# Tail of the last image: full-array matmuls for its 1x1 and output products, scaling of A moved to the Vector engine, final block computed and stored in two halves

A Trainium2 kernel in raw Bass, reviewed for correctness before it was run.

## The reference

~~~python
import numpy as np
import jax
import jax.numpy as jnp
def _softmax(x, axis=-1):
    return jax.nn.softmax(x, axis=axis)
def _gelu(x):
    return jax.nn.gelu(x, approximate=True)
def _silu(x):
    return jax.nn.silu(x)
def _sigmoid(x):
    return jax.nn.sigmoid(x)
def _layernorm(x, axis=-1, eps=1e-5):
    m = jnp.mean(x, axis=axis, keepdims=True)
    v = jnp.var(x, axis=axis, keepdims=True)
    return (x - m) / jnp.sqrt(v + eps)
def _scatter_add(tgt, idx, src, axis=0):
    return tgt.at[idx].add(src)
def _segment_sum(src, seg, n):
    return jax.ops.segment_sum(src, seg, n)
kernel_name = 'mk_conv_seq_d1_conv_nchw128_aab832'
def setup_inputs(seed: int = 0):
    np.random.seed(seed)
    _w = jnp.asarray
    def _rec_inputs():
        import jax
        import jax.numpy as jnp
        _gk = jax.random.key(seed)
        x = -0.0002928 + 1 * jax.random.normal(jax.random.fold_in(_gk, 1), (8, 128, 64, 64), jnp.float32)
        return x
    x = _rec_inputs()
    def _L0_conv_setup():
        import math
        import jax, jax.numpy as jnp
        import numpy as np
        def _unfold(x, kh, kw, dh, dw, ph, pw):
            n, c, h, w = x.shape
            xp = jnp.pad(x, ((0, 0), (0, 0), (ph, ph), (pw, pw)))
            patches = jnp.stack([xp[:, :, i * dh:i * dh + h, j * dw:j * dw + w] for i in range(kh) for j in range(kw)], axis=2)
            return patches
        key = jax.random.key(seed)
        k1, k2, k3, k4 = jax.random.split(key, 4)
        n, c, h, w = (8, 128, 64, 64)
        x = jax.random.normal(k1, (n, c, h, w), dtype=jnp.float32)
        p1_w = 0.1 * jax.random.normal(k2, (1, c, h, 1), dtype=jnp.float32)
        p7_w = jax.random.normal(k3, (c, c), dtype=jnp.float32) / np.sqrt(c)
        p10_w = jax.random.normal(k4, (c * 21, c // 4), dtype=jnp.float32) / np.sqrt(c // 4)
        return {'x': x, 'p1_w': p1_w, 'p7_w': p7_w, 'p10_w': p10_w}
    _L0_conv_all = _L0_conv_setup()
    _L0_conv_in = {k: v for k, v in _L0_conv_all.items() if k in ('p1_w', 'p7_w', 'p10_w', )}
    del _L0_conv_all
    return {
        "x": x,
        "L0_conv_p1_w": _L0_conv_in["p1_w"],
        "L0_conv_p7_w": _L0_conv_in["p7_w"],
        "L0_conv_p10_w": _L0_conv_in["p10_w"],
    }
def reference(x, L0_conv_p1_w, L0_conv_p7_w, L0_conv_p10_w):
    import jax
    import jax.numpy as jnp
    def _L0_conv_ref(x, p1_w, p7_w, p10_w):
        import math
        import jax, jax.numpy as jnp
        import numpy as np
        def _unfold(x, kh, kw, dh, dw, ph, pw):
            n, c, h, w = x.shape
            xp = jnp.pad(x, ((0, 0), (0, 0), (ph, ph), (pw, pw)))
            patches = jnp.stack([xp[:, :, i * dh:i * dh + h, j * dw:j * dw + w] for i in range(kh) for j in range(kw)], axis=2)
            return patches
        n, c, h, w = x.shape
        g = 4
        t1 = p1_w * x
        t2 = x + t1
        t4 = jax.nn.relu(x)
        t5 = _unfold(x, 3, 7, 1, 1, 1, 3)
        t7 = jnp.einsum('oc,nchw->nohw', p7_w, t4)
        t8 = _unfold(t7, 1, 5, 1, 3, 0, 6)
        t9 = x[:, :, None] - t8
        xg = t2.reshape(n, g, c // g, h, w)
        wg = p10_w.reshape(g, c * 21 // g, c // g)
        t10 = jnp.einsum('ngihw,goi->ngohw', xg, wg).reshape(n, c * 21, h, w)
        t1f = t1.reshape(n, c, h * w)
        t5f = t5.reshape(n, c * 21, h * w)
        t11 = jnp.einsum('nck,nmk->ncm', t1f, t5f) / math.sqrt(h * w)
        t12 = t9.mean(2)
        t13 = jnp.einsum('ncm,nmk->nck', t11, t10.reshape(n, c * 21, h * w))
        t13 = t13.reshape(n, c, h, w) / math.sqrt(c * 21)
        return jnp.maximum(t13, t12)
    def _gn(v, G=32, eps=1e-5):
        B_, C_, H_, W_ = v.shape
        g = v.reshape(B_, G, C_ // G, H_, W_)
        m = jnp.mean(g, axis=(2, 3, 4), keepdims=True)
        s = jnp.var(g, axis=(2, 3, 4), keepdims=True)
        return ((g - m) / jnp.sqrt(s + eps)).reshape(v.shape)
    def _ln_c(v, eps=1e-6):
        m = jnp.mean(v, axis=1, keepdims=True)
        s = jnp.var(v, axis=1, keepdims=True)
        return (v - m) / jnp.sqrt(s + eps)
    def _ln_t(v, eps=1e-5):
        m = jnp.mean(v, axis=-1, keepdims=True)
        s = jnp.var(v, axis=-1, keepdims=True)
        return (v - m) / jnp.sqrt(s + eps)
    def _to_tokens(v):
        B_, C_, H_, W_ = v.shape
        return v.reshape(B_, C_, H_ * W_).transpose(0, 2, 1)
    def _from_tokens(t, like):
        B_, C_, H_, W_ = like.shape
        return t.transpose(0, 2, 1).reshape(B_, C_, H_, W_)
    x = _L0_conv_ref(x, L0_conv_p1_w, L0_conv_p7_w, L0_conv_p10_w)
    return x
_drawn_inputs = setup_inputs
def setup_inputs(seed=0):
    import zlib
    import numpy as np
    out = dict(_drawn_inputs(seed))
    spreads = {}
    factors = {}
    for name, (base, spread) in spreads.items():
        noise = np.random.default_rng([zlib.crc32(name.encode()), seed]).standard_normal(out[name].shape)
        drawn = base * np.exp(spread * noise) if base else spread * noise
        out[name] = jnp.asarray(drawn.astype(out[name].dtype))
    for name, factor in factors.items():
        out[name] = (out[name] * factor).astype(out[name].dtype)
    return out
~~~

## The kernel before

This version passed the check below.

~~~python
from contextlib import ExitStack
import concourse.bass as bass
from concourse import mybir
P = 128
N_IMG, C, H, W = 8, 128, 64, 64
GROUPS = 4
CG = C // GROUPS
KH, KW = 3, 7
TAPS = KH * KW
PIX = H * W
HALF = 512
QUARTER = 2 * HALF
ROWS_F = 16
PHASES = 4
BLOCKS = 16
BLOCKS_PAD = 19
BLOCKS_IN = 17
PAIRS = 32
TILE = 64
SMALL_TILE = 32
WCOLS = 3 * TILE + SMALL_TILE
SETS = 3
RB_W = W + 12
PS_W = W + 6
LO = 6
SCALE = 1.0 / ((H * W) ** 0.5 * (C * TAPS) ** 0.5)
FIFTH = -1.0 / 5.0
LAST = N_IMG - 1
UNITS = N_IMG * GROUPS
SMALL = 16 * 3
WARM = 4
F32 = mybir.dt.float32
ALU = mybir.AluOpType
ACT = mybir.ActivationFunctionType
FRONT, BACK = range(2)
U_0, U_2, U_1, U_3 = (FRONT, 0), (FRONT, 1), (BACK, 1), (BACK, 2)
V_0, V_2, V_1, V_3 = range(4)
ORDER_OF = {V_0: FRONT, V_2: FRONT, V_1: BACK, V_3: BACK}
PHASES_OF = {(0, FRONT): (1, 2, 3, 4), (0, BACK): (3, 4, 1, 2), (1, FRONT): (2, 1, 4, 3), (1, BACK): (4, 3, 2, 1)}
DENSE = {True: ((0, 1), (0, 2), (1, 2)), False: ((1, 1), (1, 2), (0, 1))}
SINGLE = {4: (0, 0), 3: (1, 2), 2: (2, 1), 1: (3, 3)}
def low_phases(order, half):
    return (order == FRONT) == (half == 0)
def conv_seq_kernel(nc, x_nat, x_pix, x_conv, p1, p1T, p7T, w_tiles, out):
    with ExitStack() as ctx:
        def sb(name, shape):
            return ctx.enter_context(nc.sbuf_tensor(name, shape, F32))
        def bank(name):
            return ctx.enter_context(nc.psum_tensor(name, [P, HALF], F32))
        def sem(name):
            return ctx.enter_context(nc.semaphore(name))
        u_planes = sb("u_planes", [P, GROUPS, 2, KH, WCOLS])
        xw = sb("xw", [P, 3, 2, 2, BLOCKS_IN, PAIRS + 1])
        v_planes = sb("v_planes", [P, 3, 4, BLOCKS_PAD, PAIRS])
        q_sb = sb("q_sb", [P, HALF])
        xn = sb("xn", [P, 4, QUARTER])
        relu_pad = sb("relu_pad", [P, 2, ROWS_F, RB_W])
        pair_sum = sb("pair_sum", [P, ROWS_F, PS_W])
        box = sb("box", [P, 4, QUARTER])
        base = sb("base", [P, 8, HALF])
        t2 = sb("t2", [P, 8, HALF])
        t1T = sb("t1T", [P, 2, BLOCKS, C])
        yT = sb("yT", [P, 2, BLOCKS, C])
        p1T_sb = sb("p1T_sb", [P, 2, C])
        p1_sb = sb("p1_sb", [P, H])
        p1_plus = sb("p1_plus", [P, H])
        p7_sb = sb("p7_sb", [P, P])
        p7_fifth = sb("p7_fifth", [P, P])
        aT = sb("aT", [P, 2, P])
        ps_y = [[bank(f"ps_y{s}{e}") for e in range(2)] for s in range(SETS)]
        ps_p7 = bank("ps_p7")
        ps_t13 = bank("ps_t13")
        early_p7 = {1: ps_t13, 3: ps_y[0][1]}
        tail_p7 = {1: ps_y[2][0], 3: ps_y[2][1], 4: ps_y[0][1], 5: ps_y[2][0], 6: ps_t13}
        tail_t13 = [ps_y[0][0], ps_y[1][1], ps_y[2][1], ps_y[0][1], ps_y[2][0], ps_y[1][0], ps_t13, ps_p7]
        def p7_bank(n, h):
            if n == 0:
                return early_p7.get(h, ps_p7)
            return tail_p7.get(h, ps_p7) if n == LAST else ps_p7
        def t13_bank(n, h):
            if n == LAST:
                return tail_t13[h]
            return ps_y[0][0] if (n, h) == (LAST - 1, 7) else ps_t13
        def a_bank(n):
            return ps_y[(GROUPS * (n + 1) + 2) % SETS][0]
        w_loaded = [sem(f"w_loaded{g}") for g in range(GROUPS)]
        small_loaded = sem("small_loaded")
        xw_loaded = [[sem(f"xw_loaded{b}{order}") for order in range(2)] for b in range(3)]
        xn_loaded = [sem(f"xn_loaded{f}") for f in range(4)]
        xp_loaded = [sem(f"xp_loaded{q}") for q in range(4)]
        zeroed = sem("zeroed")
        edges_zeroed = sem("edges_zeroed")
        p1_plus_ready = sem("p1_plus_ready")
        p7_scaled = sem("p7_scaled")
        p7_bank_set = sem("p7_bank_set")
        u_steps = sem("u_steps")
        u_later = sem("u_later")
        v_ready = sem("v_ready")
        early_ready = sem("early_ready")
        pq_half = sem("pq_half")
        pq_done = sem("pq_done")
        q_copied = sem("q_copied")
        seeded = sem("seeded")
        m_half = sem("m_half")
        dense_done = sem("dense_done")
        m_done = sem("m_done")
        y_turned = sem("y_turned")
        t1_ready = sem("t1_ready")
        a_done = sem("a_done")
        aT_ready = sem("aT_ready")
        relu_ready = sem("relu_ready")
        box_steps = sem("box_steps")
        x_seeded = sem("x_seeded")
        item_half = sem("item_half")
        p7_done = sem("p7_done")
        base_ready = sem("base_ready")
        t2_ready = sem("t2_ready")
        t13_done = sem("t13_done")
        out_ready = sem("out_ready")
        stored = [sem(f"stored{h}") for h in range(8)]
        U_STEPS = 3
        BOX_STEPS = 3
        def inner(b, planes):
            return v_planes[:, b, planes, 1:1 + BLOCKS_IN, :]
        def wait(eng, s, value):
            if value > 0:
                eng.wait_ge(s, value)
        block = ctx.enter_context(nc.Block())
        @block.sync
        def _(sp):
            def load_weights(g):
                sp.dma_start(u_planes[:, g], w_tiles[g]).then_inc(w_loaded[g], 16)
            def load_group(u):
                if u >= UNITS:
                    return
                wait(sp, v_ready, 3 * (u - 3) + 3)
                for order in range(2):
                    sp.dma_start(xw[:, u % 3, order], x_conv[u // GROUPS, u % GROUPS, order]).then_inc(
                        xw_loaded[u % 3][order], 16)
            def load_natural(n, f):
                wait(sp, t2_ready, 8 * (n - 1) + 2 * f + 2)
                wait(sp, base_ready, 8 * (n - 1) + 2 * f + 2)
                sp.dma_start(xn[:, f, :], x_nat[n, :, f, :]).then_inc(xn_loaded[f], 16)
            def load_pixels(n, parts_from=0, parts_to=4):
                wait(sp, a_done, n)
                for q in range(parts_from, parts_to):
                    e, j = q // 2, 8 * (q % 2)
                    sp.dma_start(t1T[:, e, j:j + 8, :], x_pix[n, :, e, j:j + 8, :]).then_inc(xp_loaded[q], 16)
            def store(n, h):
                if n < 0:
                    return
                sp.wait_ge(out_ready, 8 * n + h + 1)
                sp.dma_start(out[n, :, h * HALF:(h + 1) * HALF], base[:, h, :]).then_inc(stored[h], 16)
            load_weights(0)
            load_group(0)
            load_weights(1)
            load_group(1)
            load_weights(2)
            load_group(2)
            sp.dma_start(p1_sb[:], p1).then_inc(small_loaded, 16)
            sp.dma_start(p7_sb[:], p7T).then_inc(small_loaded, 16)
            sp.dma_start(p1T_sb[:], p1T).then_inc(small_loaded, 16)
            load_weights(3)
            load_natural(0, 0)
            load_group(3)
            load_pixels(0, 0, 2)
            load_group(4)
            load_pixels(0, 2, 4)
            load_natural(0, 1)
            load_natural(0, 2)
            load_group(5)
            load_natural(0, 3)
            load_group(6)
            for n in range(1, N_IMG):
                u = GROUPS * n
                load_group(u + 3)
                load_natural(n, 0)
                store(n - 2, 5)
                store(n - 2, 6)
                load_natural(n, 1)
                load_group(u + 4)
                store(n - 2, 7)
                load_pixels(n)
                load_natural(n, 2)
                store(n - 1, 0)
                load_group(u + 5)
                store(n - 1, 1)
                store(n - 1, 2)
                load_natural(n, 3)
                load_group(u + 6)
                store(n - 1, 3)
                store(n - 1, 4)
            for h in range(5, 8):
                store(LAST - 1, h)
            for h in range(8):
                store(LAST, h)
            for h in range(8):
                sp.wait_ge(stored[h], 16 * N_IMG)
        @block.gpsimd
        def _(pool):
            def t1_part(n, q):
                e, j = q // 4, 4 * (q % 4)
                pool.wait_ge(xp_loaded[q // 2], 16 * (n + 1))
                part = t1T[:, e, j:j + 4, :]
                nc.gpsimd.tensor_tensor(part, part, p1T_sb[:, e, :].unsqueeze(1).broadcast_to([P, 4, C]),
                                        ALU.mult).then_inc(t1_ready, 1)
            def weights(g):
                pool.wait_ge(w_loaded[g], 16)
                both = u_planes[:, g].rearrange("p o r c -> p (o r) c")
                nc.gpsimd.tensor_tensor(both[:, 2:4], both[:, 0:4:3], both[:, 2:6:3], ALU.add).then_inc(u_later, 1)
                pool.wait_ge(u_later, U_STEPS * (g - 2) + 1)
                nc.gpsimd.tensor_tensor(both[:, 4], both[:, 3], both[:, 4], ALU.add).then_inc(u_later, 1)
                nc.gpsimd.tensor_tensor(both[:, 1], both[:, 2], both[:, 1], ALU.subtract).then_inc(u_later, 1)
            nc.gpsimd.memset(v_planes[:, :, :, 0:BLOCKS_PAD:BLOCKS_PAD - 1, :], 0.0).then_inc(edges_zeroed, 1)
            pool.wait_ge(v_ready, 3)
            weights(2)
            pool.wait_ge(v_ready, 9)
            weights(3)
            pool.wait_ge(small_loaded, SMALL)
            nc.gpsimd.tensor_scalar_add(p1_plus[:], p1_sb[:], 1.0).then_inc(p1_plus_ready, 1)
            for q in range(4):
                pool.wait_ge(m_done, 2 + q // 2)
                t1_part(0, q)
            for n in range(1, N_IMG):
                for q in range(8):
                    pool.wait_ge(m_done, GROUPS * n + 1 + q // 2)
                    t1_part(n, q)
        @block.scalar
        def _(act):
            def copy(dst, src, scale=1.0):
                return nc.scalar.activation(dst, src, ACT.Copy, scale=scale)
            def copy_two(u):
                act.wait_ge(pq_done, u + 1)
                wait(act, seeded, 2 * u)
                copy(q_sb[:], ps_y[u % SETS][1][:], 0.5).then_inc(q_copied, 1)
            def relu(n, f):
                if n < 0:
                    return
                i = 4 * n + f
                act.wait_ge(xn_loaded[f], 16 * (n + 1))
                wait(act, box_steps, BOX_STEPS * (i - 1))
                nc.scalar.activation(relu_pad[:, i % 2, :, LO:LO + W],
                                     xn[:, f, :].rearrange("p (a b) -> p a b", b=W),
                                     ACT.Relu).then_inc(relu_ready, 1)
            def seed_x(n, h):
                if n < 0:
                    return
                i = 8 * n + h
                act.wait_ge(xn_loaded[h // 2], 16 * (n + 1))
                act.wait_ge(p7_bank_set, WARM)
                if n == 0 and h < 5:
                    if h == 3:
                        act.wait_ge(y_turned, 2 * GROUPS)
                    else:
                        wait(act, base_ready, h - 1)
                elif n < LAST or h == 0:
                    act.wait_ge(base_ready, i)
                elif h in (1, 3):
                    act.wait_ge(y_turned, 2 * (UNITS - 2))
                elif h == 2:
                    act.wait_ge(base_ready, 8 * n + 1)
                elif h == 4:
                    act.wait_ge(y_turned, 2 * (UNITS - 1))
                elif h == 5:
                    act.wait_ge(base_ready, 8 * n + 2)
                elif h == 6:
                    act.wait_ge(out_ready, 8 * n - 1)
                else:
                    act.wait_ge(base_ready, 8 * n + 3)
                copy(p7_bank(n, h)[:], xn[:, h // 2, (h % 2) * HALF:(h % 2 + 1) * HALF]).then_inc(x_seeded, 1)
            def base_half(n, h):
                if n < 0:
                    return
                act.wait_ge(p7_done, 8 * n + h + 1)
                wait(act, stored[h], 16 * n)
                copy(base[:, h, :], p7_bank(n, h)[:]).then_inc(base_ready, 1)
            def t2_half(n, h):
                if n < 0:
                    return
                f = h // 2
                act.wait_ge(xn_loaded[f], 16 * (n + 1))
                act.wait_ge(p1_plus_ready, 1)
                wait(act, t13_done, 8 * (n - 1) + h + 1)
                for r in range(8):
                    at = (h % 2) * HALF + W * r
                    last = nc.scalar.activation(t2[:, h, W * r:W * (r + 1)], xn[:, f, at:at + W], ACT.Copy,
                                                scale=p1_plus[:, 8 * h + r:8 * h + r + 1])
                last.then_inc(t2_ready, 1)
            def scale_a(n):
                act.wait_ge(a_done, n + 1)
                wait(act, t13_done, 8 * (n - 1))
                copy(aT[:, n % 2, :], a_bank(n)[:, 0:P], SCALE).then_inc(aT_ready, 1)
            copy_two(0)
            copy_two(1)
            act.wait_ge(small_loaded, SMALL)
            copy(p7_fifth[:], p7_sb[:], FIFTH).then_inc(p7_scaled, 1)
            relu(0, 0)
            seed_x(0, 0)
            seed_x(0, 1)
            copy_two(2)
            t2_half(0, 0)
            copy_two(3)
            relu(0, 1)
            t2_half(0, 1)
            base_half(0, 0)
            seed_x(0, 2)
            base_half(0, 1)
            copy_two(4)
            seed_x(0, 3)
            relu(0, 2)
            t2_half(0, 2)
            scale_a(0)
            base_half(0, 2)
            seed_x(0, 4)
            base_half(0, 3)
            relu(0, 3)
            t2_half(0, 3)
            base_half(0, 4)
            seed_x(0, 5)
            copy_two(5)
            relu(1, 0)
            t2_half(0, 4)
            base_half(0, 5)
            seed_x(0, 6)
            t2_half(0, 5)
            base_half(0, 6)
            seed_x(0, 7)
            copy_two(6)
            relu(1, 1)
            t2_half(0, 6)
            base_half(0, 7)
            seed_x(1, 0)
            t2_half(0, 7)
            base_half(1, 0)
            seed_x(1, 1)
            for n in range(2, N_IMG):
                u = GROUPS * n
                late = n == 2
                copy_two(u - 1)
                if n == 2:
                    relu(n - 1, 2)
                t2_half(n - 1, 2 - 2 * late)
                base_half(n - 1, 1)
                seed_x(n - 1, 2)
                t2_half(n - 1, 3 - 2 * late)
                base_half(n - 1, 2)
                seed_x(n - 1, 3)
                copy_two(u)
                relu(n - 1, 3)
                t2_half(n - 1, 4 - 2 * late)
                base_half(n - 1, 3)
                seed_x(n - 1, 4)
                t2_half(n - 1, 5 - 2 * late)
                if late:
                    t2_half(n - 1, 4)
                scale_a(n - 1)
                relu(n, 0)
                if late:
                    t2_half(n - 1, 5)
                base_half(n - 1, 4)
                seed_x(n - 1, 5)
                copy_two(u + 1)
                relu(n, 1)
                t2_half(n - 1, 6)
                base_half(n - 1, 5)
                seed_x(n - 1, 6)
                t2_half(n - 1, 7)
                base_half(n - 1, 6)
                seed_x(n - 1, 7)
                copy_two(u + 2)
                t2_half(n, 0)
                base_half(n - 1, 7)
                seed_x(n, 0)
                relu(n, 2)
                t2_half(n, 1)
                base_half(n, 0)
                seed_x(n, 1)
            copy_two(UNITS - 1)
            seed_x(LAST, 2)
            t2_half(LAST, 2)
            base_half(LAST, 1)
            seed_x(LAST, 3)
            seed_x(LAST, 4)
            seed_x(LAST, 5)
            relu(LAST, 3)
            base_half(LAST, 2)
            seed_x(LAST, 6)
            seed_x(LAST, 7)
            t2_half(LAST, 3)
            base_half(LAST, 3)
            t2_half(LAST, 4)
            base_half(LAST, 4)
            base_half(LAST, 5)
            for h in range(5, 8):
                t2_half(LAST, h)
            scale_a(LAST)
            base_half(LAST, 6)
            base_half(LAST, 7)
        @block.vector
        def _(dve):
            def weights(g):
                dve.wait_ge(w_loaded[g], 16)
                both = u_planes[:, g].rearrange("p o r c -> p (o r) c")
                nc.vector.tensor_tensor(both[:, 2:4], both[:, 0:4:3], both[:, 2:6:3], ALU.add).then_inc(u_steps, 1)
                dve.wait_ge(u_steps, U_STEPS * g + 1)
                nc.vector.tensor_tensor(both[:, 4], both[:, 3], both[:, 4], ALU.add).then_inc(u_steps, 1)
                nc.vector.tensor_tensor(both[:, 1], both[:, 2], both[:, 1], ALU.subtract).then_inc(u_steps, 1)
            def first_rows(b, order):
                return xw[:, b, order, 0, :, 0:PAIRS], xw[:, b, order, 0, :, 1:PAIRS + 1]
            def second_rows(b, order):
                return xw[:, b, order, 1, :, 0:PAIRS], xw[:, b, order, 1, :, 1:PAIRS + 1]
            def early_planes(u):
                dve.wait_ge(xw_loaded[u][FRONT], 16)
                x0, x2 = first_rows(u, FRONT)
                x1, _ = second_rows(u, FRONT)
                if u == 0:
                    nc.vector.tensor_tensor(inner(u, V_2), x1, x2, ALU.subtract).then_inc(early_ready, 1)
                else:
                    low(u, early_ready)
                dve.wait_ge(xw_loaded[u][BACK], 16)
                sum_plane(u, early_ready)
            def early_difference(u, steps):
                x1, x3 = second_rows(u, BACK)
                nc.vector.tensor_tensor(inner(u, V_3), x3, x1, ALU.subtract).then_inc(v_ready, steps)
            def low(u, ready):
                b = u % 3
                second = first_rows(b, FRONT)[1].unsqueeze(1).broadcast_to([P, 2, BLOCKS_IN, PAIRS])
                nc.vector.tensor_tensor(inner(b, slice(V_0, V_2 + 1)), xw[:, b, FRONT, :, :, 0:PAIRS], second,
                                        ALU.subtract).then_inc(ready, 1)
            def sum_plane(u, ready):
                b = u % 3
                nc.vector.tensor_tensor(inner(b, V_1), second_rows(b, BACK)[0], first_rows(b, BACK)[1],
                                        ALU.add).then_inc(ready, 1)
            def planes_low(u):
                if u >= UNITS:
                    return
                dve.wait_ge(xw_loaded[u % 3][FRONT], 16 * (u // 3 + 1))
                wait(dve, m_done, u - 2)
                low(u, v_ready)
            def planes_high(u):
                if u >= UNITS:
                    return
                b = u % 3
                dve.wait_ge(xw_loaded[b][BACK], 16 * (u // 3 + 1))
                sum_plane(u, v_ready)
                x1, x3 = second_rows(b, BACK)
                nc.vector.tensor_tensor(inner(b, V_3), x3, x1, ALU.subtract).then_inc(v_ready, 1)
            def seeds(u):
                one, two = ps_y[u % SETS]
                dve.wait_ge(pq_done, u + 1)
                dve.wait_ge(q_copied, u + 1)
                nc.vector.scalar_tensor_tensor(out=two[:], in0=one[:], scalar=0.5, in1=q_sb[:], op0=ALU.mult,
                                               op1=ALU.add).then_inc(seeded, 1)
                dve.wait_ge(seeded, 2 * u + 1)
                nc.vector.scalar_tensor_tensor(out=one[:], in0=one[:], scalar=0.5, in1=q_sb[:], op0=ALU.mult,
                                               op1=ALU.subtract).then_inc(seeded, 1)
            def turn_y(u):
                if u < 0:
                    return
                n, g = u // GROUPS, u % GROUPS
                dve.wait_ge(m_done, u + 1)
                wait(dve, a_done, n)
                for e in range(2):
                    nc.vector.transpose(yT[:, e, :, CG * g:CG * (g + 1)], ps_y[u % SETS][e][:].rearrange(
                        "p (j r) -> p j r", r=PAIRS)).then_inc(y_turned, 1)
            def box_pairs(n, f):
                if n < 0:
                    return
                i = 4 * n + f
                dve.wait_ge(relu_ready, i + 1)
                wait(dve, box_steps, BOX_STEPS * (i - 1) + 2)
                r = relu_pad[:, i % 2]
                nc.vector.tensor_tensor(pair_sum[:], r[:, :, 0:PS_W], r[:, :, 3:3 + PS_W],
                                        ALU.add).then_inc(box_steps, 1)
            def box_fours(n, f):
                if n < 0:
                    return
                dve.wait_ge(box_steps, BOX_STEPS * (4 * n + f) + 1)
                wait(dve, p7_done, 8 * (n - 1) + 2 * f + 2)
                nc.vector.tensor_tensor(box[:, f, :].rearrange("p (a b) -> p a b", b=W), pair_sum[:, :, 0:W],
                                        pair_sum[:, :, 6:6 + W], ALU.add).then_inc(box_steps, 1)
            def box_last(n, f):
                if n < 0:
                    return
                i = 4 * n + f
                dst = box[:, f, :].rearrange("p (a b) -> p a b", b=W)
                dve.wait_ge(box_steps, BOX_STEPS * i + 2)
                nc.vector.tensor_tensor(dst, dst, relu_pad[:, i % 2, :, 12:12 + W], ALU.add).then_inc(box_steps, 1)
            def t1_quarter(n, q):
                e, j = q // 2, 8 * (q % 2)
                dve.wait_ge(xp_loaded[q], 16 * (n + 1))
                part = t1T[:, e, j:j + 8, :]
                nc.vector.tensor_tensor(part, part, p1T_sb[:, e, :].unsqueeze(1).broadcast_to([P, 8, C]),
                                        ALU.mult).then_inc(t1_ready, 2)
            def max_half(n, h):
                if n < 0:
                    return
                dve.wait_ge(t13_done, 8 * n + h + 1)
                dve.wait_ge(base_ready, 8 * n + h + 1)
                nc.vector.tensor_tensor(base[:, h, :], t13_bank(n, h)[:], base[:, h, :],
                                        ALU.max).then_inc(out_ready, 1)
            def box_sums(n, f):
                box_pairs(n, f)
                box_fours(n, f)
                box_last(n, f)
            nc.vector.memset(relu_pad[:, 1], 0.0).then_inc(zeroed, 1)
            nc.vector.memset(relu_pad[:, 0], 0.0).then_inc(zeroed, 1)
            weights(0)
            early_planes(0)
            weights(1)
            early_planes(1)
            x0, x2 = first_rows(0, FRONT)
            nc.vector.tensor_tensor(inner(0, V_0), x0, x2, ALU.subtract).then_inc(v_ready, 1)
            early_difference(0, 2)
            seeds(0)
            early_difference(1, 3)
            planes_low(2)
            planes_high(2)
            turn_y(0)
            seeds(1)
            planes_low(3)
            planes_high(3)
            box_pairs(0, 0)
            turn_y(1)
            seeds(2)
            box_fours(0, 0)
            planes_low(4)
            planes_high(4)
            turn_y(2)
            seeds(3)
            box_last(0, 0)
            planes_low(5)
            planes_high(5)
            dve.wait_ge(small_loaded, SMALL)
            t1_quarter(0, 2)
            t1_quarter(0, 3)
            turn_y(3)
            seeds(4)
            box_sums(0, 1)
            planes_low(6)
            planes_high(6)
            box_sums(0, 2)
            max_half(0, 0)
            box_pairs(0, 3)
            box_fours(0, 3)
            turn_y(4)
            seeds(5)
            box_last(0, 3)
            max_half(0, 1)
            planes_low(7)
            planes_high(7)
            box_pairs(1, 0)
            max_half(0, 2)
            turn_y(5)
            seeds(6)
            box_fours(1, 0)
            box_last(1, 0)
            max_half(0, 3)
            planes_low(8)
            planes_high(8)
            max_half(0, 4)
            for n in range(2, N_IMG):
                u = GROUPS * n
                turn_y(u - 2)
                seeds(u - 1)
                if n == 2:
                    box_pairs(1, 1)
                    box_fours(1, 1)
                box_last(n - 1, 1)
                max_half(n - 2, 5)
                planes_low(u + 1)
                planes_high(u + 1)
                if n > 2:
                    box_pairs(n - 1, 2)
                max_half(n - 2, 6)
                turn_y(u - 1)
                seeds(u)
                if n == 2:
                    box_pairs(1, 2)
                box_fours(n - 1, 2)
                max_half(n - 2, 7)
                planes_low(u + 2)
                planes_high(u + 2)
                box_last(n - 1, 2)
                box_sums(n - 1, 3)
                box_pairs(n, 0)
                box_fours(n, 0)
                max_half(n - 1, 0)
                turn_y(u)
                seeds(u + 1)
                box_last(n, 0)
                max_half(n - 1, 1)
                planes_low(u + 3)
                planes_high(u + 3)
                box_pairs(n, 1)
                max_half(n - 1, 2)
                turn_y(u + 1)
                seeds(u + 2)
                box_fours(n, 1)
                max_half(n - 1, 3)
                planes_low(u + 4)
                planes_high(u + 4)
                if n == LAST:
                    box_last(LAST, 1)
                    box_pairs(LAST, 2)
                    box_fours(LAST, 2)
                max_half(n - 1, 4)
            seeds(UNITS - 1)
            max_half(LAST - 1, 5)
            turn_y(UNITS - 2)
            box_last(LAST, 2)
            max_half(LAST - 1, 6)
            turn_y(UNITS - 1)
            max_half(LAST - 1, 7)
            box_sums(LAST, 3)
            for h in range(8):
                max_half(LAST, h)
        @block.tensor
        def _(pe):
            def rows_of(half):
                return slice(TILE * half, TILE * half + TILE)
            def weights_of(rows, u, plane, at, width):
                order, row = plane
                return u_planes[rows, u % GROUPS, order, row, at:at + width]
            def data_of(rows, u, plane, block):
                return v_planes[rows, u % 3, plane, block:block + BLOCKS, :].rearrange("p j r -> p (j r)")
            def dense(u, k, planes, start=False):
                for half in range(2):
                    for dst, weights, data in planes:
                        pair, at = DENSE[low_phases(ORDER_OF[data], half)][k]
                        last = nc.tensor.matmul(
                            dst[TILE * pair:TILE * pair + TILE, :], weights_of(rows_of(half), u, weights, TILE * k, TILE),
                            data_of(rows_of(half), u, data, at), start=start, stop=False, skip_group_check=True)
                return last
            def singles(u, planes):
                for dst, weights, data in planes:
                    for quarter, phase in enumerate(PHASES_OF[u % 2, ORDER_OF[data]]):
                        rows = slice(SMALL_TILE * quarter, SMALL_TILE * quarter + SMALL_TILE)
                        to, at = SINGLE[phase]
                        last = nc.tensor.matmul(
                            dst[SMALL_TILE * to:SMALL_TILE * to + SMALL_TILE, :],
                            weights_of(rows, u, weights, 3 * TILE, SMALL_TILE),
                            data_of(rows, u, data, at), start=False, stop=False, skip_group_check=True)
                return last
            def half_product(dst, weights, data, half, start=False):
                rows = rows_of(half)
                for pair in range(2):
                    cols = slice(TILE * pair, TILE * pair + TILE)
                    last = nc.tensor.matmul(dst[cols, 0:data.shape[-1]], weights[rows, cols], data[rows, :],
                                            start=start, stop=False, skip_group_check=True)
                return last
            def planes_12(u):
                one, two = ps_y[u % SETS]
                return (two, U_2, V_2), (one, U_1, V_1)
            def planes_03(u):
                even, odd = ps_y[u % SETS]
                return (even, U_0, V_0), (odd, U_3, V_3)
            def one_two(u, k):
                if k == 0:
                    if u == 0:
                        pe.wait_ge(edges_zeroed, 1)
                    if u < 2:
                        pe.wait_ge(early_ready, 2 * u + 2)
                        pe.wait_ge(u_steps, U_STEPS * (u + 1))
                    else:
                        pe.wait_ge(v_ready, 3 * u + 2)
                        if u < GROUPS:
                            pe.wait_ge(u_later, U_STEPS * (u - 1))
                    wait(pe, y_turned, 2 * (u - SETS) + 2)
                    if u % GROUPS == 2:
                        wait(pe, aT_ready, u // GROUPS)
                    if u == 6:
                        pe.wait_ge(base_ready, 4)
                if k == 2:
                    pe.wait_ge(pq_half, u + 1)
                last = dense(u, k, planes_12(u), k == 0)
                if k == 1:
                    last.then_inc(pq_half, 1)
                if k == 2 and u == 0:
                    last.then_inc(dense_done, 1)
            def zero_three(u, k):
                if k == 0:
                    pe.wait_ge(seeded, 2 * u + 2)
                    pe.wait_ge(v_ready, 3 * u + 3)
                if k == 2:
                    pe.wait_ge(m_half, u + 1)
                last = dense(u, k, planes_03(u))
                if k == 1:
                    last.then_inc(m_half, 1)
                if k == 2:
                    last.then_inc(dense_done, 1)
            def single_taps(u):
                pe.wait_ge(dense_done, u + 1)
                if u < UNITS:
                    singles(u, planes_12(u)).then_inc(pq_done, 1)
                if u > 0:
                    singles(u - 1, planes_03(u - 1)).then_inc(m_done, 1)
            def y_times_t1(n):
                pe.wait_ge(y_turned, 8 * n + 8)
                pe.wait_ge(t1_ready, 8 * n + 8)
                for t in range(2 * BLOCKS):
                    e, j = t // BLOCKS, t % BLOCKS
                    last = nc.tensor.matmul(a_bank(n)[:, 0:P], yT[:, e, j, :], t1T[:, e, j, :], start=t == 0,
                                            stop=t == 2 * BLOCKS - 1)
                last.then_inc(a_done, 1)
            def p7_rows(n, h, half, first=False):
                if first:
                    pe.wait_ge(box_steps, BOX_STEPS * (4 * n + h // 2 + 1))
                    if n == 0 and h == 0:
                        pe.wait_ge(p7_scaled, 1)
                    pe.wait_ge(x_seeded, 8 * n + h + 1)
                return half_product(p7_bank(n, h), p7_fifth,
                                    box[:, h // 2, (h % 2) * HALF:(h % 2 + 1) * HALF], half)
            def t13_rows(n, h, half, first=False):
                if first:
                    pe.wait_ge(aT_ready, n + 1)
                    pe.wait_ge(t2_ready, 8 * n + h + 1)
                    if (n, h) == (0, 0):
                        pe.wait_ge(base_ready, 2)
                    if n < LAST:
                        wait(pe, out_ready, 8 * n + h - (t13_bank(n, h) is not ps_t13))
                    if (n, h) == (LAST - 1, 7):
                        pe.wait_ge(y_turned, 2 * (UNITS - 1))
                return half_product(t13_bank(n, h), aT[:, n % 2, :], t2[:, h, :], half, first)
            def outputs_first(p, t, item):
                for n, h in (p,):
                    if n >= 0:
                        last = p7_rows(n, h, 0, True)
                for n, h in (t,):
                    if n >= 0:
                        last = t13_rows(n, h, 1, True)
                if p[0] >= 0:
                    last.then_inc(item_half, 1)
            def outputs_second(p, t, item):
                if p[0] >= 0:
                    pe.wait_ge(item_half, item)
                if t[0] >= 0:
                    t13_rows(*t, 0).then_inc(t13_done, 1)
                if p[0] >= 0:
                    p7_rows(*p, 1).then_inc(p7_done, 1)
            def pair_first(n, h):
                p7_rows(n, h, 0, True)
                p7_rows(n, h + 1, 1, True).then_inc(item_half, 2)
            def pair_second(n, h):
                pe.wait_ge(item_half, 8 * n + h + 2)
                p7_rows(n, h, 1).then_inc(p7_done, 1)
                p7_rows(n, h + 1, 0).then_inc(p7_done, 1)
            def slot(u, p_a, t_a, p_b, t_b, turned=None):
                item_a, item_b = 8 * p_a[0] + p_a[1] + 1, 8 * p_b[0] + p_b[1] + 1
                one_two(u, 0)
                outputs_first(p_a, t_a, item_a)
                one_two(u, 1)
                outputs_second(p_a, t_a, item_a)
                if turned is not None:
                    y_times_t1(turned)
                one_two(u, 2)
                zero_three(u - 1, 0)
                zero_three(u - 1, 1)
                outputs_first(p_b, t_b, item_b)
                zero_three(u - 1, 2)
                outputs_second(p_b, t_b, item_b)
                single_taps(u)
            pe.wait_ge(zeroed, 1)
            zeros = relu_pad[:, 1].rearrange("p a b -> p (a b)")
            for bank_set in (ps_p7[:, 0:HALF // 2], ps_t13, ps_p7, ps_p7):
                nc.tensor.matmul(bank_set[:], zeros[:, 0:P], zeros[:, 0:bank_set.shape[-1]], start=True,
                                 stop=True).then_inc(p7_bank_set, 1)
            for u in range(4):
                for k in range(3):
                    one_two(u, k)
                if u > 0:
                    for k in range(3):
                        zero_three(u - 1, k)
                single_taps(u)
            for k in range(3):
                one_two(4, k)
            zero_three(3, 0)
            zero_three(3, 1)
            pair_first(0, 0)
            zero_three(3, 2)
            pair_second(0, 0)
            single_taps(4)
            one_two(5, 0)
            one_two(5, 1)
            y_times_t1(0)
            pair_first(0, 2)
            one_two(5, 2)
            pair_second(0, 2)
            zero_three(4, 0)
            zero_three(4, 1)
            outputs_first((0, 4), (0, 0), 5)
            zero_three(4, 2)
            outputs_second((0, 4), (0, 0), 5)
            single_taps(5)
            for n in range(1, N_IMG):
                u = GROUPS * n
                if n > 1:
                    slot(u, (n - 1, 1), (n - 2, 5), (n - 1, 2), (n - 2, 6))
                    slot(u + 1, (n - 1, 3), (n - 2, 7), (n - 1, 4), (n - 1, 0), n - 1)
                slot(u + 2, (n - 1, 5), (n - 1, 1), (n - 1, 6), (n - 1, 2))
                slot(u + 3, (n - 1, 7), (n - 1, 3), (n, 0), (n - 1, 4))
            done = 8 * LAST
            p_a, t_a, p_b, t_b, p_c, t_c = ((LAST, 1), (LAST - 1, 5), (LAST, 2), (LAST - 1, 6), (LAST, 3), (LAST - 1, 7))
            outputs_first(p_a, t_a, done + 2)
            outputs_second(p_a, t_a, done + 2)
            zero_three(UNITS - 1, 0)
            zero_three(UNITS - 1, 1)
            outputs_first(p_b, t_b, done + 3)
            zero_three(UNITS - 1, 2)
            outputs_second(p_b, t_b, done + 3)
            single_taps(UNITS)
            outputs_first(p_c, t_c, done + 4)
            pair_first(LAST, 4)
            outputs_second(p_c, t_c, done + 4)
            pair_second(LAST, 4)
            y_times_t1(LAST)
            pair_first(LAST, 6)
            def bank_free(h):
                held = {2: 3, 3: 4, 4: 5, 6: 6, 7: 7}.get(h)
                if held is not None:
                    pe.wait_ge(base_ready, 8 * LAST + held + 1)
                elif h == 0:
                    pe.wait_ge(out_ready, 8 * LAST)
                elif h == 1:
                    pe.wait_ge(y_turned, 2 * UNITS)
            def last_first(h):
                bank_free(h)
                bank_free(h + 1)
                t13_rows(LAST, h, 0, True)
                t13_rows(LAST, h + 1, 1, True).then_inc(item_half, 1)
            def last_second(h):
                pe.wait_ge(item_half, done + 9 + h // 2)
                t13_rows(LAST, h, 1).then_inc(t13_done, 1)
                t13_rows(LAST, h + 1, 0).then_inc(t13_done, 1)
            last_first(0)
            pair_second(LAST, 6)
            last_first(2)
            last_second(0)
            last_first(4)
            last_second(2)
            last_first(6)
            last_second(4)
            last_second(6)
def weight_tiles(p10):
    import numpy as np
    w = p10.reshape(GROUPS, CG, KH, KW, CG)
    out = np.zeros((GROUPS, P, 2, KH, WCOLS), p10.dtype)
    for g in range(GROUPS):
        for order in range(2):
            for quarter, phase in enumerate(PHASES_OF[g % 2, order]):
                rows = slice(CG * quarter, CG * quarter + CG)
                for k, (pair, at) in enumerate(DENSE[phase <= 2]):
                    for s in range(2):
                        tap = phase + PHASES * (at - 1) - (2 * pair + s)
                        out[g, rows, order, :, TILE * k + CG * s:TILE * k + CG * s + CG] = w[g, :, :, tap]
                to, at = SINGLE[phase]
                out[g, rows, order, :, 3 * TILE:] = w[g, :, :, phase + PHASES * (at - 1) - to]
    return out
def kernel(**inputs):
    import numpy as np
    import concourse.bacc as bacc
    from concourse.bass_utils import run_bass_kernel_spmd
    x = np.asarray(inputs["x"])
    p1 = np.asarray(inputs["L0_conv_p1_w"])
    p7 = np.asarray(inputs["L0_conv_p7_w"])
    p10 = np.asarray(inputs["L0_conv_p10_w"])
    x_pix = np.ascontiguousarray(
        x.reshape(N_IMG, C, PAIRS, 2, BLOCKS, PHASES).transpose(0, 5, 2, 3, 4, 1)).reshape(N_IMG, P, 2, BLOCKS, C)
    xp = np.pad(x, ((0, 0), (0, 0), (1, 1), (6, PHASES * BLOCKS_PAD - W - 6)))
    rows = xp.reshape(N_IMG, GROUPS, CG, PAIRS + 1, 2, BLOCKS_PAD, PHASES).transpose(0, 1, 6, 2, 4, 5, 3)
    rows = rows[..., 1:1 + BLOCKS_IN, :]
    x_conv = np.empty((N_IMG, GROUPS, 2, PHASES) + rows.shape[3:], x.dtype)
    for g in range(GROUPS):
        for order in range(2):
            x_conv[:, g, order] = rows[:, g, [phase - 1 for phase in PHASES_OF[g % 2, order]]]
    x_conv = x_conv.reshape(N_IMG, GROUPS, 2, P, 2, BLOCKS_IN, PAIRS + 1)
    p1_rows = p1.reshape(C, PAIRS, 2).transpose(1, 2, 0)
    arrays = {
        "x_nat": np.ascontiguousarray(x.reshape(N_IMG, C, 4, QUARTER)),
        "x_pix": x_pix,
        "x_conv": x_conv,
        "p1": np.ascontiguousarray(p1.reshape(C, H)),
        "p1T": np.ascontiguousarray(np.broadcast_to(p1_rows, (PHASES, PAIRS, 2, C))).reshape(P, 2, C),
        "p7T": np.ascontiguousarray(p7.T),
        "w_tiles": weight_tiles(p10),
    }
    nc = bacc.Bacc("TRN2", target_bir_lowering=False, num_devices=1)
    args = [nc.dram_tensor(name, a.shape, F32, kind="ExternalInput").ap() for name, a in arrays.items()]
    out = nc.dram_tensor("out", (N_IMG, C, PIX), F32, kind="ExternalOutput").ap()
    conv_seq_kernel(nc, *args, out)
    result = run_bass_kernel_spmd(nc, [arrays], core_ids=[0]).results[0]["out"]
    return np.ascontiguousarray(result).reshape(N_IMG, C, H, W)
~~~

## The change

The change shortens the drain after the last convolution unit. The last two 1x1 products and all eight output products of the last image become plain 128-row matmuls, replacing interleaved row halves that needed `item_half` handshakes. The scaling of A into `aT` moves from the Scalar queue, where it stood behind the `t2` blocks, to the Vector engine. The last 512-column block is produced, maximised and stored as two 256-column parts, so that the maximum and the store of the first part overlap the matmul of the second.

~~~diff
--- before.py
+++ after.py
@@ -191,12 +191,17 @@
                 store(n - 1, 3)
                 store(n - 1, 4)
             for h in range(5, 8):
                 store(LAST - 1, h)
+            for h in range(7):
+                store(LAST, h)
+            for part in range(2):
+                at = part * HALF // 2
+                sp.wait_ge(out_ready, 8 * LAST + 8 + part)
+                sp.dma_start(out[LAST, :, 7 * HALF + at:7 * HALF + at + HALF // 2],
+                             base[:, 7, at:at + HALF // 2]).then_inc(stored[7], 16)
             for h in range(8):
-                store(LAST, h)
-            for h in range(8):
-                sp.wait_ge(stored[h], 16 * N_IMG)
+                sp.wait_ge(stored[h], 16 * (N_IMG + (h == 7)))
         @block.gpsimd
         def _(pool):
             def t1_part(n, q):
                 e, j = q // 4, 4 * (q % 4)
@@ -392,9 +397,8 @@
             base_half(LAST, 4)
             base_half(LAST, 5)
             for h in range(5, 8):
                 t2_half(LAST, h)
-            scale_a(LAST)
             base_half(LAST, 6)
             base_half(LAST, 7)
         @block.vector
         def _(dve):
@@ -612,10 +616,18 @@
             max_half(LAST - 1, 6)
             turn_y(UNITS - 1)
             max_half(LAST - 1, 7)
             box_sums(LAST, 3)
-            for h in range(8):
+            dve.wait_ge(a_done, N_IMG)
+            nc.vector.tensor_scalar_mul(aT[:, LAST % 2, :], a_bank(LAST)[:, 0:P], SCALE).then_inc(aT_ready, 1)
+            for h in range(7):
                 max_half(LAST, h)
+            dve.wait_ge(base_ready, 8 * N_IMG)
+            for part in range(2):
+                cols = slice(part * HALF // 2, part * HALF // 2 + HALF // 2)
+                dve.wait_ge(t13_done, 8 * LAST + 8 + part)
+                nc.vector.tensor_tensor(base[:, 7, cols], t13_bank(LAST, 7)[:, cols], base[:, 7, cols],
+                                        ALU.max).then_inc(out_ready, 1)
         @block.tensor
         def _(pe):
             def rows_of(half):
                 return slice(TILE * half, TILE * half + TILE)
@@ -813,35 +825,28 @@
             pair_first(LAST, 4)
             outputs_second(p_c, t_c, done + 4)
             pair_second(LAST, 4)
             y_times_t1(LAST)
-            pair_first(LAST, 6)
-            def bank_free(h):
-                held = {2: 3, 3: 4, 4: 5, 6: 6, 7: 7}.get(h)
-                if held is not None:
-                    pe.wait_ge(base_ready, 8 * LAST + held + 1)
+            for h in (6, 7):
+                pe.wait_ge(box_steps, BOX_STEPS * 4 * N_IMG)
+                pe.wait_ge(x_seeded, done + h + 1)
+                nc.tensor.matmul(p7_bank(LAST, h)[:], p7_fifth[:], box[:, 3, (h % 2) * HALF:(h % 2 + 1) * HALF],
+                                 start=False, stop=False, skip_group_check=True).then_inc(p7_done, 1)
+            pe.wait_ge(aT_ready, N_IMG)
+            held = {2: 3, 3: 4, 4: 5, 6: 6, 7: 7}
+            for h in range(8):
+                pe.wait_ge(t2_ready, done + h + 1)
+                if h in held:
+                    pe.wait_ge(base_ready, done + held[h] + 1)
                 elif h == 0:
-                    pe.wait_ge(out_ready, 8 * LAST)
+                    pe.wait_ge(out_ready, done)
                 elif h == 1:
                     pe.wait_ge(y_turned, 2 * UNITS)
-            def last_first(h):
-                bank_free(h)
-                bank_free(h + 1)
-                t13_rows(LAST, h, 0, True)
-                t13_rows(LAST, h + 1, 1, True).then_inc(item_half, 1)
-            def last_second(h):
-                pe.wait_ge(item_half, done + 9 + h // 2)
-                t13_rows(LAST, h, 1).then_inc(t13_done, 1)
-                t13_rows(LAST, h + 1, 0).then_inc(t13_done, 1)
-            last_first(0)
-            pair_second(LAST, 6)
-            last_first(2)
-            last_second(0)
-            last_first(4)
-            last_second(2)
-            last_first(6)
-            last_second(4)
-            last_second(6)
+                parts = 1 + (h == 7)
+                width = HALF // parts
+                for at in range(0, HALF, width):
+                    nc.tensor.matmul(t13_bank(LAST, h)[:, at:at + width], aT[:, LAST % 2, :], t2[:, h, at:at + width],
+                                     start=True, stop=True, skip_group_check=True).then_inc(t13_done, 1)
 def weight_tiles(p10):
     import numpy as np
     w = p10.reshape(GROUPS, CG, KH, KW, CG)
     out = np.zeros((GROUPS, P, 2, KH, WCOLS), p10.dtype)
~~~

## The check

The check is the build for the chip, then a run in the instruction-level simulator with its race detector on. The run must end, and the outputs must be finite and agree with the reference within bounds. The ways it can end:

A. it passes
B. a data race: two accesses to the same memory (SBUF, PSUM or DRAM) that nothing orders, a PSUM bank conflict among them
C. a semaphore race: a wait that different increments can meet, or an increment or clear that is not ordered with a wait and can change what the wait sees
D. deadlock or hang: instructions wait on each other for ever, whether the build finds the cycle, the simulator stops, or the run times out
E. NaN or inf turns up in an output or on the way
F. wrong values: finite, but they differ from the reference by more than the check allows
G. a read of memory that was never written or still holds another tile's data, or an access out of bounds
H. the build refuses the kernel: no space, an operand or instruction that the hardware rules do not allow, or a check of the builder such as low-precision accumulation
I. the chip stops the program with an error

## The review, before the run

**Counts**
- `t13_done`: seven blocks bring it to 63 and the two parts to 64 and 65. The Vector engine waits for `8 * LAST + 8 + part`, which is 64 and 65.
- `out_ready`: `max_half` for h 0..6 ends at 63 and the parts give 64 and 65. Sync waits for the same two values.
- `stored[7]`: seven earlier images plus two parts make 9 × 16 = 144, and the last wait is `16 * (N_IMG + (h == 7))` = 144. Both DMAs may be in flight together, but only the full sum meets that wait. `base_half(LAST, 7)` needs only 112, reached before either part is issued.
- `p7_done`: `pair_second(LAST, 4)` leaves 62, and the two full matmuls give 63 and 64, as `base_half` 6 and 7 expect.
- `item_half` has no remaining wait beyond `pair_second(LAST, 4)`.

**`aT` and `aT_ready`**
- The removed wait was `t13_done` 48, guarding slot 1 against image 5's reads. The Vector engine has already passed `max_half(LAST - 1, 7)`, which needs 56.
- The semaphore now has two incrementing engines. PE waits for 7 before image 6's products, and `a_done` 8 comes later, so the Vector increment follows all the Scalar ones.

**Full `p7` products**
- They equal the sum of the two row halves, with `start=False` on a Scalar seed. Bits in `ps_t13` and `ps_p7` stay set from earlier matmuls.
- `x_seeded` 63 and 64 and `box_steps` 96 are waited for.

**Banks of the last products, at bank level**
- h=0, `ps_y[0][0]`: `out_ready` 56 covers the reader of (6,7).
- h=1, `ps_y[1][1]`: `y_turned` 64.
- h=2, 3, 4, 6, 7: `base_ready` 60, 61, 62, 63, 64 cover the 1x1 results held there.
- h=5, `ps_y[1][0]` holds A: `aT_ready` 8 follows the Vector read.

**Deadlock**
- `box_sums(LAST, 3)`, which PE's `p7` products need, precedes the Vector wait on `a_done`.
- Scalar's `t2_half` 5..7 need `t13_done` up to 56, already issued. No cycle appears.

**Least trusted place: h = 7 in two parts**
- `parts = 1 + (h == 7)` issues two matmuls into one bank, `ps_p7`: columns 0:256, then 256:512. Each output covers all 128 partitions, hence all four quadrants. PE waits for nothing between them.
- The first increments `t13_done` to 64. On that value the Vector engine runs `tensor_tensor(base[:, 7, cols], t13_bank(LAST, 7)[:, cols], ...)`, reading columns 0:256 of `ps_p7`.
- Nothing orders that read against the second matmul's write. The wait for 65 stands only before the second read.
- `dve.wait_ge(base_ready, 8 * N_IMG)` does not help, because PE needed the same value before writing either part.
- The bytes are disjoint, but the Trainium skill's "PSUM — Partial Sum Buffer" says a TensorE write and a VectorE read in the same bank and quadrant collide even at disjoint columns. It says the hardware does not arbitrate, and that guarding must be by bank × quadrant.
- The overlap is likely in time as well: the second matmul directly follows the one that releases the reader. At best the Vector engine is a little late, finishing `max_half(LAST, 6)`.
- The second `start=True` clears written bits for the whole bank but not data, so part 0's values survive in PSUM. The fault is the access conflict, not the accumulation.
- Every other bank here is handed over whole. A cure is to put the second half in a different free bank, or to read part 0 only after `t13_done` 65.

**Other checks**
- The store of part 0 reads `base[:, 7, 0:256]` while the Vector engine writes 256:512. These SBUF ranges are disjoint and each is ordered by `out_ready`.
- `tensor_scalar_mul` has one PSUM input and an immediate, and its output is fp32 in SBUF.

Chances: A 12%, B 79%, C 2%, D 2%, E 1%, F 1%, G 1%, H 1%, I 1%.
Forecast: B

## The result

The version failed with a data race.

~~~text
PsumBankConflict: PSUM bank conflict (core 0): DVE READ(ps_p7) and the earlier PE WRITE(ps_p7) both use PSUM bank 6, partitions 0-31, and nothing orders them: the earlier instruction is PE instruction #2023 and engine DVE is only synchronized with PE instructions through #2022. Two engines may not access one 2048-byte PSUM bank within the same 32-partition quadrant at the same time, reads included and whether or not their bytes overlap (here partitions 0-127 on PE and 0-127 on DVE): the bank is one single-ported RAM per partition and the hardware does not arbitrate. On trn2 the NEFF runs to completion and NRT reports TRAINIUM_NC_ERROR_TYPE_PSUM_COLLISION (NRT_EXEC_COMPLETED_WITH_ERR, code 1004), a colliding read can return corrupted data and a colliding Activation or DVE write is mostly dropped; measured for every pairing of a PE write, an Activation read or write and a DVE read or write in one block, clean across quadrants and across banks. Order the two with a semaphore wait, or put them on different banks. (neuron-cc's scheduler fences such pairs, in a pass concourse does not run; Tile serializes the accesses to each PSUM bank.)
Prior Instruction I-5549 :  PE Matmult out=[dt.float32@ps_p7_set+256:[[512, 128], [1, 256]]] in=[dt.float32@t2_set+3840:[[4096, 128], [1, 256]], dt.float32@aT_set+128:[[256, 128], [1, 128]]] start_tensor_calc=True stop_tensor_calc=True tile_size=(128, 128) tile_position=(0, 0)  update:S[t13_done]++1
Current Instruction I-2897 : DVE TensorTensor wait:S[t13_done]>=64 out=[dt.float32@base_set+3584:[[4096, 128], [1, 256]]] in=[dt.float32@ps_p7_set:[[512, 128], [1, 256]], dt.float32@base_set+3584:[[4096, 128], [1, 256]]] op=AluOpType.max  update:S[out_ready]++1
~~~

## The repair

A later version passed the same check. Against the failing version:

~~~diff
--- before.py
+++ after.py
@@ -81,6 +81,8 @@
             if n == LAST:
                 return tail_t13[h]
             return ps_y[0][0] if (n, h) == (LAST - 1, 7) else ps_t13
+        def last_bank(part):
+            return t13_bank(LAST, 7 * (1 - part))
         def a_bank(n):
             return ps_y[(GROUPS * (n + 1) + 2) % SETS][0]
         w_loaded = [sem(f"w_loaded{g}") for g in range(GROUPS)]
@@ -625,7 +627,7 @@
             for part in range(2):
                 cols = slice(part * HALF // 2, part * HALF // 2 + HALF // 2)
                 dve.wait_ge(t13_done, 8 * LAST + 8 + part)
-                nc.vector.tensor_tensor(base[:, 7, cols], t13_bank(LAST, 7)[:, cols], base[:, 7, cols],
+                nc.vector.tensor_tensor(base[:, 7, cols], last_bank(part)[:, cols], base[:, 7, cols],
                                         ALU.max).then_inc(out_ready, 1)
         @block.tensor
         def _(pe):
@@ -841,11 +843,15 @@
                     pe.wait_ge(out_ready, done)
                 elif h == 1:
                     pe.wait_ge(y_turned, 2 * UNITS)
-                parts = 1 + (h == 7)
-                width = HALF // parts
-                for at in range(0, HALF, width):
-                    nc.tensor.matmul(t13_bank(LAST, h)[:, at:at + width], aT[:, LAST % 2, :], t2[:, h, at:at + width],
+                if h < 7:
+                    nc.tensor.matmul(t13_bank(LAST, h)[:], aT[:, LAST % 2, :], t2[:, h, :],
                                      start=True, stop=True, skip_group_check=True).then_inc(t13_done, 1)
+            for part in range(2):
+                cols = slice(part * HALF // 2, part * HALF // 2 + HALF // 2)
+                if part == 1:
+                    pe.wait_ge(out_ready, done + 1)
+                nc.tensor.matmul(last_bank(part)[:, cols], aT[:, LAST % 2, :], t2[:, 7, cols],
+                                 start=True, stop=True, skip_group_check=True).then_inc(t13_done, 1)
 def weight_tiles(p10):
     import numpy as np
     w = p10.reshape(GROUPS, CG, KH, KW, CG)
~~~

## Which parts matter

Each of these was run through the same check:

- only the part of the repair at lines 84 to 84 (from `def a_bank(n):`) of the failing version: failed with a data race, as before
- the repair without its part at lines 628 to 628 (from `nc.vector.tensor_tensor(base[:, 7, cols], t13_bank(LAST, 7)[:, cols], `) of the failing version: gave wrong values ("output 0 (8, 128, 64, 64): relative error 8.582e-02 (under 2e-2 is asked for); farthest at (7, 109, 60, 4): -4.328413009643555 for -0.0756969228386879")
- the repair without its part at lines 844 to 849 (from `parts = 1 + (h == 7)`) of the failing version: failed with a data race, as before

## Why

**The fault.** Block 7 of the last image is the only output block handed over in two column parts of one PSUM bank. In the PE block, `parts = 1 + (h == 7)` makes two matmuls. Both write `t13_bank(LAST, h)[:, at:at + width]`, and for h = 7 `tail_t13` gives `ps_p7`. The first covers columns 0:256, the second 256:512, both on all 128 partitions. Nothing makes PE wait between them.

**How the message comes about.** The earlier blocks bring `t13_done` to 63. The first half raises it to 64 and the second to 65. On the Vector engine, part 0 runs `dve.wait_ge(t13_done, 8 * LAST + 8 + part)` with value 64, then reads `t13_bank(LAST, 7)[:, cols]` at columns 0:256.

That wait orders the read after the first matmul only. The report says just this: the Vector engine is synchronized through PE instruction #2022, and the conflicting write is #2023, at `ps_p7_set+256`. The wait for 65 comes only before the second read. `dve.wait_ge(base_ready, 8 * N_IMG)` adds nothing, because PE waited for the same 64 before either write.

The bytes are disjoint. The rule is per bank and 32-partition quadrant, and there the two accesses overlap.

**What the repair does.**
- `last_bank(part)` returns `t13_bank(LAST, 7 * (1 - part))`. Part 0 stays in `ps_p7`, and part 1 moves to block 0's bank, `ps_y[0][0]`. Once PE uses it, the read released by 64 and the write that follows are in different banks.
- Block 0's result is still in `ps_y[0][0]` until the Vector engine has taken its maximum. The new `pe.wait_ge(out_ready, done + 1)` asks for 57, which `max_half(LAST, 0)` raises.
- The Vector engine reads `last_bank(part)[:, cols]`, so the second half is taken from where PE now puts it.

This is a cure: the colliding accesses no longer share a bank, and the reused bank is handed over by a semaphore.

**What the runs of parts show.** The helper alone leaves the race, since nothing calls it. Without the PE part the race stays: both halves still go to `ps_p7`. Without the Vector part the race is gone but the values are wrong. The worst element, (7, 109, 60, 4), is pixel 60 × 64 + 4 = 3844, column 260 of block 7, so it lies in the second half. There the Vector engine reads `ps_p7` columns 256:512, which by the code still hold the 1x1 result. The maximum then returns that result alone. This last step is inferred.

So the PE lines remove the race and the Vector lines keep the values right with them.

**What has nothing to do with it.** These all remain in the version that passed:
- the split store and the count of 144 on `stored[7]`;
- the scaling of `aT` on the Vector engine;
- the whole-array `p7` products.

**Not settled.** The new `out_ready` wait was not removed on its own. By the code, without it the write to `ps_y[0][0]` would be unordered with `max_half(LAST, 0)` (not run). Raising the first wait to 65 should also order the pair, at the price of the overlap (not run). What the split saves in time is not shown.

## On a chip

Yes, if the two accesses overlap in time, which is plausible because the second matmul directly follows the one that releases the read. The Trainium skill's "PSUM — Partial Sum Buffer" states that a TensorE write and a VectorE read in one bank and quadrant raise `PSUM_COLLISION` (status 1004) even on disjoint columns, and that colliding reads mostly return wrong data. How often this kernel's timing would hit it is not shown.

## The review in hindsight

The review forecast the right letter and named the exact pair. The deciding step was to treat the split block apart from the blocks that own a whole bank, and to ask what orders each read against the next write: "Nothing orders that read against the second matmul's write. The wait for 65 stands only before the second read." It also closed the tempting way out by noting that `base_ready` 64 had already been met by PE before both writes, and it kept the accumulation bits apart from the access conflict.

One step is left unsaid in the proposed cure, "put the second half in a different free bank". `tail_t13` already assigns all eight banks to the eight last blocks, so no bank is free without a further handover. The repair added `pe.wait_ge(out_ready, done + 1)` before writing block 0's bank a second time. The review's second cure, reading part 0 only after 65, was not run.

## What to carry to other kernels

When a PSUM result is split so that its consumer can start on the first part, check the bank and quadrant of each part, not just its columns: a producer still writing the rest of the same bank in the same quadrants conflicts with the reader. Of the producer's matmuls, a semaphore value that releases the first read covers only those up to that increment, so look at the next write the producer issues with no wait. When the second part is moved to another bank, find the earlier accesses to that bank by other engines, make the producer wait for them, and point the consumer at the new bank too.
